# A change to a kernel

A Trainium2 kernel in Tile for eight cores. Each change is traced through the code before it is run; then its result is given, and at the end why.

## The inputs

From the reference program:

~~~python
kernel_name = 'mk_xattn_ffn_d1_seqx_r2_340537'
~~~

The reference program's inputs, by name, type and shape, before any split over the cores:

~~~text
x: bfloat16 [8, 512, 2048]
ctx_4096: bfloat16 [8, 512, 2048]
L0_ffn_W: bfloat16 [2048, 2048]
L0_ffn_bias: bfloat16 [2048]
L0_ffn_A: bfloat16 [16, 16, 2048]
L0_ffn_Bf: bfloat16 [16, 2048, 16]
L0_ffn_coeffs: bfloat16 [16]
L0_ffn_scales: bfloat16 [16]
~~~

## The kernel

This version passes the check below.

~~~python
import numpy as np
import concourse.bass as bass
import concourse.tile as tile
from concourse import mybir
from concourse.libnrt import (
    PhysicalAddress,
    get_dma_mask_from_physical,
    logical_to_physical_core_id,
)
BF = mybir.dt.bfloat16
FH = mybir.dt.float16
F32 = mybir.dt.float32
OP = mybir.AluOpType
ACT = mybir.ActivationFunctionType
ENG = mybir.EngineType
GROUPS = [list(range(8))]
P = 128
CORES = ("core_a", "core_b", "hbm")
def input_shard_spec():
    return {
        "x": (CORES, None, None),
        "ctx_4096": (CORES, None, None),
        "L0_ffn_W": (CORES, None),
        "L0_ffn_Bf": (None, CORES, None),
    }
def _bases():
    s = 1 / np.sqrt(512.0)
    ks = np.concatenate([[256], np.arange(1, 256)])[None, :]
    cyc, odd = 2 * np.pi * ks / 512, 2 * np.pi * (2 * np.arange(256)[None, :] + 1) / 1024
    j = np.arange(256)[:, None]
    h = np.where(j == 0, 0.5, 1.0)
    FC, FS, NC, NS = (s * f(w * (j - 255.5)) for w in (cyc, odd) for f in (np.cos, np.sin))
    KC, KS, KN, KM = (s * f(w * j) * h for w in (cyc, odd) for f in (np.cos, np.sin))
    FC[:, 0] = 0
    KS[:, 0] = 0
    dc = np.zeros((256, 128))
    dc[:, 0] = h[:, 0] / 1024
    last = np.zeros((128, 128))
    last[0, 0] = 0.5
    wr = np.where(ks.T == 256, 1.0, 2.0)
    t = np.arange(256)[None, :] + 0.5
    IC, IS = wr * np.cos(cyc.T * t), -wr * np.sin(cyc.T * t)
    IC[0] = 0
    HC, HS = np.cos(odd.T * t), -np.sin(odd.T * t)
    fold = lambda m: m.reshape(2, 128, -1).transpose(1, 0, 2).reshape(128, -1)
    fwd = np.concatenate([fold(m) for m in (FC, FS, KC, KS, dc)] + [last] + [fold(m) for m in (KN, KM, NC, NS)], 1)
    inv = np.concatenate([fold(m) for m in (IC, IS, IC / 2, IS / 2, HC, HS)], 1)
    eye = np.eye(128)
    eyes = np.concatenate([eye, eye, eye, -eye], 1)
    return (a.astype(np.float16) for a in (fwd, inv, eyes))
def kernel(tc, ins, outs):
    nc = tc.nc
    x, ctx = ins["x"], ins["ctx_4096"]
    W, A, Bf = ins["L0_ffn_W"], ins["L0_ffn_A"], ins["L0_ffn_Bf"]
    out = outs[0]
    fwd_np, inv_np, eyes_np = _bases()
    fwd_d = nc.inline_tensor(fwd_np, name="fwd_basis")
    inv_d = nc.inline_tensor(inv_np, name="inv_basis")
    eyes_d = nc.inline_tensor(eyes_np, name="eyes")
    NFW = fwd_np.shape[1]
    flip_d = nc.dram_tensor("flip", [256, 2048], FH)
    land = nc.dram_tensor("land", [4, 8, P * 2048], BF)
    from contextlib import ExitStack
    with ExitStack() as es:
        pool = lambda name, bufs=1, **k: es.enter_context(tc.sbuf_pool(name=name, bufs=bufs, **k))
        const = pool("const")
        keep = pool("keep")
        small = pool("small", 4)
        mid = pool("mid")
        dbl = pool("dbl", 2)
        tri = pool("tri", 3)
        quad = pool("quad", 4)
        ps = es.enter_context(tc.psum_pool(name="ps", bufs=2))
        xt = keep.tile([P, 4, 2048], BF, name="xt")
        x2 = xt[:].bitcast(FH)
        wall = keep.tile([P, 8, 16, 256], FH, name="wall")
        wmine = keep.tile([P, 16, 256], FH, name="wmine")
        fwd = const.tile([P, NFW], FH, name="fwd")
        inv = const.tile([P, 6, 2, 256], FH, name="inv")
        eyes = const.tile([P, 512], FH, name="eyes")
        vl = const.tile([P, 2048], BF, name="vl")
        eyeb = const.tile([P, P], BF, name="eyeb")
        bt = const.tile([P, 2, 256], FH, name="bt")
        eps = const.tile([P, 1], F32, name="eps")
        junk = const.tile([P, 1], F32, name="junk")
        avg = const.tile([P, P], FH, name="avg")
        mrow = const.tile([P, 256], FH, name="mrow")
        xi = const.tile([P, 2], mybir.dt.int32, name="xi")
        ki = const.tile([P, 2, 4], mybir.dt.int32, name="ki")
        ones = const.tile([1, P], FH, name="ones")
        yi = const.tile([P, 2], mybir.dt.int32, name="yi")
        mv1 = const.tile([P, 4, 2], F32, name="mv1")
        rs1 = const.tile([P, 4], F32, name="rs1")
        wa = wall[:, 0:2].rearrange("p a j o -> p (a j o)").bitcast(BF).rearrange("p (i d) -> p i d", i=4)
        jk = wall[:, 2, 0:8].rearrange("p j o -> p (j o)")
        tt, ts = nc.vector.tensor_tensor, nc.vector.tensor_scalar
        at = bass.IndirectOffsetOnAxis
        order, first_order = ExitStack(), ExitStack()
        order.enter_context(tc.manual_schedule(engines={ENG.PE, ENG.Activation, ENG.DVE}))
        first_order.enter_context(tc.manual_schedule(engines={ENG.Pool, ENG.SP}))
        nc.vector.memset(eps[:], 1e-5)
        nc.vector.memset(avg[:], -1 / 2048.0)
        nc.vector.memset(ones[:], 1.0)
        nc.scalar.activation(junk[:], eps[:], ACT.Sqrt)
        nc.gpsimd.iota(xi[:], pattern=[[-P, 2]], base=511, channel_multiplier=-1)
        for j in range(2):
            nc.sync.dma_start(out=xt[:, j, :], in_=x[0, j * P : (j + 1) * P, :])
            last_x = nc.gpsimd.indirect_dma_start(out=xt[:, 2 + j, :], out_offset=None, in_=x[0], in_offset=at(ap=xi[:, j : j + 1], axis=0))
        nc.gpsimd.iota(ki[:], pattern=[[-P * 4, 2], [1, 4]], base=1020, channel_multiplier=-4)
        nc.gpsimd.iota(yi[:], pattern=[[-P, 2]], base=255, channel_multiplier=-1)
        kts = []
        def load_ctx(c):
            kt = dbl.tile([P, 4, 512], BF, name="kt")
            first = nc.sync.dma_start(out=kt[:, 0:2, :], in_=ctx[0, 255:511, c * 512 : (c + 1) * 512].rearrange("(j p) f -> p j f", p=P))
            for j in range(2):
                nc.gpsimd.indirect_dma_start(
                    out=kt[:, 2 + j, :],
                    out_offset=None,
                    in_=ctx[0].rearrange("r (c f) -> (r c) f", c=4),
                    in_offset=at(ap=ki[:, j, c : c + 1], axis=0),
                )
            nc.sync.dma_start(out=vl[:, c * 512 : (c + 1) * 512], in_=ctx[0, 511, c * 512 : (c + 1) * 512].partition_broadcast(P))
            kts.append(kt)
            return first
        load_ctx(0)
        nc.gpsimd.dma_start(out=fwd[:, 0:2432], in_=fwd_d[:, 0:2432])
        nc.gpsimd.dma_start(out=inv[:, 0:2], in_=inv_d[:, 0:1024].rearrange("p (m t f) -> p m t f", m=2, t=2))
        tc.add_manual_dep(
            load_ctx(1).ins,
            last_x.ins.name,
            mybir.DependencyInfo(mybir.DependencyClass.Sync, mybir.DependencyReason.DATA),
            reason="x first",
        )
        nc.gpsimd.dma_start(out=fwd[:, 2432:NFW], in_=fwd_d[:, 2432:NFW])
        bfl = small.tile([P, 2, 256], BF, name="bfl", bufs=1)
        cw = small.tile([P, 2, 2], BF, name="cw", bufs=1)
        wv = small.tile([P, 2], F32, name="wv", bufs=1)
        def load_weights():
            nc.sync.dma_start(out=eyes[:], in_=eyes_d[:, :])
            nc.sync.dma_start(out=wa[:, 0:2, :], in_=W[:, :].rearrange("(h p) d -> p h d", p=P))
            for h in range(2):
                nc.sync.dma_start(
                    out=bfl[:, h, :].rearrange("p (e r) -> p e r", e=16),
                    in_=Bf[:, h * P : (h + 1) * P, :].rearrange("e o r -> o e r"),
                )
                for i, nm in enumerate(("L0_ffn_coeffs", "L0_ffn_scales")):
                    src = ins[nm][h * 8 : (h + 1) * 8].unsqueeze(1).unsqueeze(2).to_broadcast([8, 16, 1])
                    nc.sync.dma_start(out=cw[:, h, i : i + 1], in_=src)
            nc.sync.dma_start(out=wa[:, 2:4, :], in_=A[:, :, :].rearrange("e r d -> (e r) d").rearrange("(h p) d -> p h d", p=P))
            nc.sync.dma_start(out=inv[:, 2:6], in_=inv_d[:, 1024:3072].rearrange("p (m t f) -> p m t f", m=4, t=2))
        FC, FS, KC, KS, KN, KM, NC, NS = range(8)
        fb = lambda m, t, f: fwd[:, m * 512 + (m >= 4) * 384 + t * 256 + f * P :][:, 0:P]
        IC, IS, GC, GS, HC, HS = range(6)
        vl2 = vl[:].bitcast(FH)
        def dft(dst, m, src, extra=()):
            pt = ps.tile([P, 2, 512], F32, name="dftps", tag="a")
            for f in range(2):
                mms = [(fb(m, t, f), src[:, t, :]) for t in range(2)] + (list(extra) if f == 0 else [])
                for i, (a, b) in enumerate(mms):
                    nc.tensor.matmul(pt[:, f, :], lhsT=a, rhs=b, start=(i == 0), stop=(i == len(mms) - 1))
            nc.scalar.copy(dst, pt[:])
        KF, K, QF, Q, S = ([None] * 4 for _ in range(5))
        def k_fold(c, eng, parts=range(3)):
            cs = slice(c * 512, (c + 1) * 512)
            kt = kts[c]
            if 0 in parts:
                KF[c] = mid.tile([P, 2, 512], FH, name="ke"), kt[:, 0:2, :].bitcast(FH)
            ke, ko = KF[c]
            if 0 in parts:
                eng.tensor_tensor(out=ke[:], in0=kt[:, 0:2, :], in1=kt[:, 2:4, :], op=OP.add)
            if 1 in parts:
                eng.tensor_tensor(out=ko, in0=kt[:, 0:2, :], in1=kt[:, 2:4, :], op=OP.subtract)
            if 2 in parts:
                eng.tensor_tensor(out=ke[:], in0=ke[:], in1=vl2[:, cs].unsqueeze(1).to_broadcast([P, 2, 512]), op=OP.subtract)
        def k_cyc(c):
            ke, ko = KF[c]
            K[c] = kc, ks = tri.tile([P, 4, 512], FH, name="kc"), tri.tile([P, 4, 512], FH, name="ks")
            dft(kc[:, 0:2], KC, ke)
            const_part = [(fwd[:, 2048 + t * P : 2176 + t * P], ke[:, t, :]) for t in range(2)]
            const_part.append((fwd[0:1, 2304:2432], vl2[0:1, c * 512 : (c + 1) * 512]))
            dft(ks[:, 0:2], KS, ko, const_part)
        def k_odd(c):
            (ke, ko), (kc, ks) = KF[c], K[c]
            dft(kc[:, 2:4], KN, ke)
            dft(ks[:, 2:4], KM, ko)
        def q_fold(c):
            cs = slice(c * 512, (c + 1) * 512)
            xn = mid.tile([P, 4, 512], FH, name="xn")
            qe = mid.tile([P, 2, 512], FH, name="qe")
            QF[c] = qe, xn[:, 0:2, :]
            for j in range(4):
                ts(out=xn[:, j, :], in0=xt[:, j, cs], scalar1=mv1[:, j, 0:1], scalar2=rs1[:, j : j + 1], op0=OP.subtract, op1=OP.mult)
            tt(out=qe[:], in0=xn[:, 0:2, :], in1=xn[:, 2:4, :], op=OP.add)
            tt(out=xn[:, 0:2, :], in0=xn[:, 0:2, :], in1=xn[:, 2:4, :], op=OP.subtract)
        def q_dft(c):
            qe, qo = QF[c]
            Q[c] = qc, qs = mid.tile([P, 2, 512], FH, name="qc"), mid.tile([P, 2, 512], FH, name="qs")
            dft(qc[:], FC, qe)
            dft(qs[:], FS, qo)
        def cross(c):
            (qc, qs), (kc, ks) = Q[c], K[c]
            S[c] = s = mid.tile([P, 2, 2, 512], FH, name="S")
            tt(out=s[:, 0], in0=qc[:], in1=kc[:, 0:2], op=OP.mult)
            tt(out=s[:, 1], in0=qc[:], in1=ks[:, 0:2], op=OP.mult)
            tt(out=qc[:], in0=qs[:], in1=ks[:, 0:2], op=OP.mult)
            tt(out=qs[:], in0=qs[:], in1=kc[:, 0:2], op=OP.mult)
            tt(out=s[:, 0], in0=s[:, 0], in1=qc[:], op=OP.add)
            tt(out=s[:, 1], in0=s[:, 1], in1=qs[:], op=OP.subtract)
        scs = {}
        def corr(c, ct):
            cp = ps.tile([P, 2, 256], F32, name="cp", tag="corr")
            for m in range(2):
                for f in range(2):
                    nc.tensor.matmul(cp[:, m, :], lhsT=S[c][:, m, f, ct * P : (ct + 1) * P], rhs=inv[:, IC + m, f, :], start=(f == 0), stop=(f == 1))
            eo = dbl.tile([P, 2, 256], F32, name="eo")
            nc.scalar.copy(eo[:], cp[:])
            sc = quad.tile([P, 2, 257], F32, name="sc")
            scs[c, ct] = sc
            flat = sc[:].rearrange("p a b -> p (a b)")
            pool_tt = nc.gpsimd.tensor_tensor
            pool_tt(out=flat[:, 1:256], in0=eo[:, 0, 0:255], in1=eo[:, 1, 0:255], op=OP.add)
            pool_tt(out=flat[:, 257:512], in0=eo[:, 0, 1:256], in1=eo[:, 1, 1:256], op=OP.subtract)
            pool_tt(out=flat[:, 512:513], in0=eo[:, 0, 255:256], in1=eo[:, 1, 255:256], op=OP.add)
            pool_tt(out=flat[:, 0:1], in0=eo[:, 0, 0:1], in1=eo[:, 1, 0:1], op=OP.subtract)
        wns = {}
        def top(c, cts):
            ws = []
            for ct in cts:
                m8, n8 = small.tile([P, 8], F32, name="m8"), small.tile([P, 8], F32, name="n8")
                nm = small.tile([P, 2], F32, name="nm")
                ex = quad.tile([P, 2, 256], FH, name="ex")
                rest = dbl.tile([P, 2, 256], F32, name="rest")
                wns[c, ct] = ex, nm
                ws.append((scs[c, ct][:, :, 0:256], m8, n8, nm, ex, rest))
            for cp, m8, n8, nm, ex, rest in ws:
                nc.vector.max(out=m8[:], in_=cp)
            for cp, m8, n8, nm, ex, rest in ws:
                ts(out=nm[:, 0:1], in0=m8[:, 0:1], scalar1=-1.0, scalar2=None, op0=OP.mult)
                nc.scalar.activation(ex[:], cp, ACT.Exp, bias=nm[:, 0:1], scale=1.0)
            for cp, m8, n8, nm, ex, rest in ws:
                nc.vector.match_replace(out=rest[:], in_to_replace=m8[:], in_values=cp, imm_value=-3.0e38)
            for cp, m8, n8, nm, ex, rest in ws:
                nc.vector.max(out=n8[:], in_=rest[:])
            for cp, m8, n8, nm, ex, rest in ws:
                nc.vector.scalar_tensor_tensor(out=ex[:], in0=cp, scalar=n8[:, 3:4], in1=ex[:], op0=OP.is_ge, op1=OP.mult, accum_out=nm[:, 1:2])
            for cp, m8, n8, nm, ex, rest in ws:
                nc.vector.reciprocal(nm[:, 1:2], nm[:, 1:2])
        def top_scale(c, ct):
            ex, nm = wns[c, ct]
            nc.scalar.mul(ex[:], ex[:], nm[:, 1:2])
        WF = [None] * 4
        def w_fold(c, ct):
            if ct == 0:
                WF[c] = mid.tile([P, 4, 512], FH, name="wf")
            wn = wns[c, ct][0]
            wp = ps.tile([P, 4, P], F32, name="wp", tag="corr")
            for t in range(2):
                o2 = wp[:, 2 * t : 2 * t + 2, :]
                for h in range(2):
                    nc.tensor.matmul(o2, lhsT=wn[:, h, t * P : (t + 1) * P], rhs=eyes[:, h * 256 : (h + 1) * 256], start=(h == 0), stop=(h == 1))
            nc.scalar.copy(WF[c][:, :, ct * P : (ct + 1) * P], wp[:])
        WS = [None] * 4
        def w_dft(c):
            wfr = WF[c][:].rearrange("p (t e) c -> p e t c", e=2)
            WS[c] = wc, ws = mid.tile([P, 4, 512], FH, name="wc"), mid.tile([P, 4, 512], FH, name="ws")
            dft(wc[:, 0:2], FC, wfr[:, 0])
            dft(ws[:, 0:2], FS, wfr[:, 1])
            dft(wc[:, 2:4], NC, wfr[:, 0])
            dft(ws[:, 2:4], NS, wfr[:, 1])
        PR = [None] * 4
        def conv_mul(c):
            (kc, ks), (wc, ws) = K[c], WS[c]
            pr = mid.tile([P, 4, 512], FH, name="pr")
            PR[c] = pr, kc
            for h in (slice(0, 4),) if c < 2 else (slice(0, 2), slice(2, 4)):
                tt(out=pr[:, h], in0=kc[:, h], in1=wc[:, h], op=OP.mult)
                tt(out=kc[:, h], in0=kc[:, h], in1=ws[:, h], op=OP.mult)
                tt(out=wc[:, h], in0=ks[:, h], in1=wc[:, h], op=OP.mult)
                tt(out=ws[:, h], in0=ks[:, h], in1=ws[:, h], op=OP.mult)
                tt(out=kc[:, h], in0=kc[:, h], in1=wc[:, h], op=OP.subtract)
                tt(out=pr[:, h], in0=pr[:, h], in1=ws[:, h], op=OP.add)
        cvs, evs, uvs = {}, {}, {}
        def conv(c, i):
            t, o = divmod(i, 2)
            re, im = PR[c]
            cv = cvs[c, i] = ps.tile([P, 512], F32, name="cv", tag="conv")
            g, h = ((GC, re), (HS, im)) if o == 0 else ((HC, re), (GS, im))
            mms = [(inv[:, m, f, t * P : (t + 1) * P], src[:, f + (2 if m >= HC else 0), :]) for m, src in (g, h) for f in range(2)]
            if o == 0:
                mms.insert(0, (ones[:], K[c][1][0:1, 0, :]))
            for k, (a, b) in enumerate(mms):
                nc.tensor.matmul(cv[:], lhsT=a, rhs=b, start=(k == 0), stop=(k == len(mms) - 1))
        def conv_out(c, i, eng=None):
            t, o = divmod(i, 2)
            if o == 0:
                evs[c, t] = mid.tile([P, 2, 512], FH, name="ev")
            ev = evs[c, t]
            nc.scalar.copy(ev[:, o, :], cvs[c, i][:])
            if o == 1:
                eng = eng or nc.gpsimd
                uv = uvs[c, t] = mid.tile([P, 2, 512], FH, name="uv")
                eng.tensor_tensor(out=uv[:, 0, :], in0=ev[:, 0, :], in1=ev[:, 1, :], op=OP.add)
                eng.tensor_tensor(out=uv[:, 1, :], in0=ev[:, 0, :], in1=ev[:, 1, :], op=OP.subtract)
        def residual(c, t, eng):
            both = slice(t, t + 3, 2)
            cs = slice(c * 512, (c + 1) * 512)
            eng.tensor_tensor(out=x2[:, both, cs], in0=uvs[c, t][:], in1=xt[:, both, cs], op=OP.add)
        def w_small():
            tt(out=wv[:], in0=cw[:, :, 0], in1=cw[:, :, 1], op=OP.mult)
            for g in range(2):
                pt = ps.tile([P, 2, P], BF, name="pt", tag="conv")
                for h in range(2):
                    nc.tensor.transpose(pt[:, h, :], bfl[:, h, g * P : (g + 1) * P], eyeb[:])
                ts(out=bt[:, g, :].rearrange("p (h q) -> p h q", h=2), in0=pt[:], scalar1=wv[:, g : g + 1], scalar2=None, op0=OP.mult)
        def w_eff(j):
            pw = ps.tile([P, 2, 256], F32, name="pw", tag="conv")
            for k in range(2):
                ds = slice((j + k) * P, (j + k + 1) * P)
                for g in range(2):
                    nc.tensor.matmul(pw[:, k, :], lhsT=wa[:, 2 + g, ds], rhs=bt[:, g, :], start=(g == 0), stop=False)
                for h in range(2):
                    nc.tensor.matmul(pw[:, k, h * P : (h + 1) * P], lhsT=wa[:, h, ds], rhs=eyes[:, 0:P], start=False, stop=(h == 1))
            nc.scalar.copy(wmine[:, j : j + 2, :], pw[:])
        def w_centre():
            pm = ps.tile([P, 256], F32, name="pm", tag="conv")
            for j in range(16):
                nc.tensor.matmul(pm[:], lhsT=avg[:], rhs=wmine[:, j, :], start=(j == 0), stop=(j == 15))
            nc.scalar.copy(mrow[:], pm[:])
            for j in range(0, 16, 4):
                tt(out=wmine[:, j : j + 4, :], in0=wmine[:, j : j + 4, :], in1=mrow[:].unsqueeze(1).to_broadcast([P, 4, 256]), op=OP.add)
        gathers = ExitStack()
        def w_gather():
            cc = gathers.enter_context(tc.collective(replica_groups=GROUPS, shared_outs=[wall[:]], sems=1))
            inc = cc.remote_dma_broadcast_einops(
                wall[:].rearrange("p r j o -> p r (j o)"),
                wmine[:].rearrange("p j o -> p (j o)"),
                remote_sem=cc.sems[0],
                repeat="R p f -> S p R f",
            )
            return lambda: cc.wait_inc(cc.sems[0], inc, acquire=[wall[:]])
        double_last = lambda c: nc.scalar.mul(vl2[:, c * 512 : (c + 1) * 512], vl[:, c * 512 : (c + 1) * 512], 2.0)
        double_last(0)
        sm = small.tile([P, 2], F32, name="sm")
        nc.scalar.activation(jk, xt[:, 2, :], ACT.Square, accum_out=sm[:, 1:2])
        nc.scalar.activation(jk, xt[:, 2, :], ACT.Identity, accum_out=sm[:, 0:1])
        load_weights()
        for j in (0, 1, 3):
            st = small.tile([P, 4, 6], F32, name="st")
            for c in range(4):
                nc.vector.bn_stats(out=st[:, c, :], in_=xt[:, j, c * 512 : (c + 1) * 512])
            nc.vector.bn_aggr(out=mv1[:, j, :], in_=st[:])
        ts(out=sm[:], in0=sm[:], scalar1=1 / 2048.0, scalar2=None, op0=OP.mult)
        nc.vector.tensor_copy(mv1[:, 2, 0:1], sm[:, 0:1])
        tt(out=mv1[:, 2, 1:2], in0=sm[:, 0:1], in1=sm[:, 0:1], op=OP.mult)
        tt(out=mv1[:, 2, 1:2], in0=sm[:, 1:2], in1=mv1[:, 2, 1:2], op=OP.subtract)
        nc.scalar.activation(rs1[:], mv1[:, :, 1], ACT.Sqrt, bias=eps[:], scale=1.0)
        nc.scalar.activation(junk[:], rs1[:, 0:1], ACT.Exp, scale=0.0)
        k_fold(0, nc.vector)
        nc.vector.reciprocal(rs1[:], rs1[:])
        q_fold(0)
        warm = ps.tile([P, 512], F32, name="warm", tag="conv")
        for i in range(32):
            nc.tensor.matmul(warm[:], lhsT=avg[:], rhs=xt[:, i // 12, (i % 4) * 512 : (i % 4 + 1) * 512], start=True, stop=True)
        k_cyc(0)
        q_dft(0)
        double_last(1)
        q_fold(1)
        k_odd(0)
        k_fold(1, nc.vector)
        cross(0)
        k_cyc(1)
        nc.vector.tensor_copy(eyeb[:], eyes[:, 0:P])
        corr(0, 0)
        corr(0, 1)
        load_ctx(2)
        for c in range(4):
            corr(c, 2)
            corr(c, 3)
            if c < 2:
                double_last(c + 2)
                k_fold(c + 2, nc.gpsimd, [0])
            top(c, (0, 1))
            for i in range(2):
                if c > 0:
                    conv(c - 1, i)
                elif i == 0:
                    k_odd(1)
                    load_ctx(3)
                else:
                    q_dft(1)
                    w_small()
            for i in range(2):
                top_scale(c, i)
            if c > 0:
                for i in range(2):
                    conv_out(c - 1, i)
            if c < 2:
                k_fold(c + 2, nc.gpsimd, [1, 2])
            if c == 1:
                w_centre()
                gathered = w_gather()
            top(c, (2, 3))
            for i in range(2):
                w_fold(c, i)
            for i in range(2, 4):
                if c > 0:
                    conv(c - 1, i)
                else:
                    w_eff(4 * i - 8)
                    w_eff(4 * i - 6)
            for i in range(2, 4):
                top_scale(c, i)
            for i in range(2, 4):
                w_fold(c, i)
            if c > 0:
                residual(c - 1, 0, nc.gpsimd)
                for i in range(2, 4):
                    conv_out(c - 1, i)
            if c == 3:
                nc.scalar.activation(junk[:], wns[3, 3][1][:, 1:2], ACT.Sqrt)
            w_dft(c)
            if c < 3:
                cross(c + 1)
            if c < 2:
                q_fold(c + 2)
                k_cyc(c + 2)
            conv_mul(c)
            if c < 3:
                corr(c + 1, 0)
                corr(c + 1, 1)
            if c > 0:
                residual(c - 1, 1, nc.gpsimd)
            if c == 0:
                w_eff(8)
                w_eff(10)
            if c < 2:
                k_odd(c + 2)
                q_dft(c + 2)
            if c == 0:
                w_eff(12)
                w_eff(14)
        first_order.close()
        gathered()
        gathers.close()
        bias = vl
        nc.sync.dma_start(out=bias[:], in_=ins["L0_ffn_bias"][:].partition_broadcast(P))
        xT = lambda l: wmine[:, (l % 2) * 8 : (l % 2) * 8 + 8, :].rearrange("p a (b q) -> p (a b) q", b=2)
        def transp(l, j0, n):
            tp = ps.tile([P, n, P], FH, name="tp", tag="corr")
            for j in range(n):
                nc.tensor.transpose(tp[:, j, :], x2[:, l, (j0 + j) * P : (j0 + j + 1) * P], eyes[:, 0:P])
            nc.scalar.copy(xT(l)[:, j0 : j0 + n, :], tp[:])
        def ffn(fp, l, o0, js, n=1024):
            w = min(n, 512)
            for o in range(0, n, 512):
                r = (o0 + o) // 256
                for j in js:
                    nc.tensor.matmul(
                        fp[:, o // 512, 0:w].rearrange("p (r o) -> p r o", o=256),
                        lhsT=xT(l)[:, j, :],
                        rhs=wall[:, r : r + w // 256, j, :],
                        start=(j == 0),
                        stop=(j == 15),
                    )
        def rstd2(l):
            mv = small.tile([P, 4], F32, name="mv2")
            st = small.tile([P, 4, 6], F32, name="st")
            for c in range(4):
                nc.vector.bn_stats(out=st[:, c, :], in_=x2[:, l, c * 512 : (c + 1) * 512])
            nc.vector.bn_aggr(out=mv[:, 0:2], in_=st[:])
            nc.scalar.activation(mv[:, 3:4], mv[:, 1:2], ACT.Sqrt, bias=eps[:], scale=1.0)
            nc.vector.reciprocal(mv[:, 3:4], mv[:, 3:4])
            return mv
        def add_bias(l):
            tt(out=x2[:, l, :], in0=x2[:, l, :], in1=bias[:], op=OP.add)
        n_ob = [0]
        def finish_cols(cc, fp, mv, l, o0, n, sem):
            ob = mid.tile([P, 2048], BF, name="ob", tag=("wc", "ws")[n_ob[0] % 2])
            n_ob[0] += 1
            os_ = slice(o0, o0 + n)
            nc.vector.scalar_tensor_tensor(out=ob[:, 0:n], in0=fp.rearrange("p a b -> p (a b)")[:, 0:n], scalar=mv[:, 3:4], in1=x2[:, l, os_], op0=OP.mult, op1=OP.add)
            ls = slice(l * P, (l + 1) * P)
            ld = land[l, :, o0 * P : (o0 + n) * P].rearrange("r (p o) -> r p o", p=P)
            for arm in tc.SwitchCoreId([ENG.Pool, ENG.SP], n=128):
                r = arm.logical % 8
                base = arm.logical - r
                phys = lambda q: logical_to_physical_core_id(base + q, arm.node_id_4, trn_type="TRN2")
                if r == 0:
                    if l == 0 and o0 == 0:
                        cc.wait_entry_barrier(synchronizes=[land[:]])
                    tot = sum(bin(get_dma_mask_from_physical(phys(q), arm.pa.phys)).count("1") for q in range(1, 8))
                    nc.sync.dma_start(out=out[0, ls, os_], in_=ob[:, 0:n])
                    cc.wait_inc(sem, tot, acquire=[ld])
                    for q in range(1, 8):
                        nc.sync.dma_start(out=out[q, ls, os_], in_=ld[q])
                else:
                    dp = PhysicalAddress.from_phys(phys(0), node_id=arm.node_id_4)
                    cc.remote_dma(
                        ld[r],
                        ob[:, 0:n],
                        remote_sem=sem,
                        pid=dp.pnc,
                        routing_id=dp.rid,
                        dma_engine_mask=get_dma_mask_from_physical(arm.pa.phys, dp.phys),
                    )
        with tc.collective(replica_groups=GROUPS, shared_outs=[land[:]], sems=10) as cc:
            fps = [ps.tile([P, 2, 512], F32, name="fp", tag="a") for _ in range(2)]
            transp(0, 0, 8)
            transp(0, 8, 4)
            ffn(fps[0], 0, 0, range(12))
            transp(1, 0, 8)
            transp(1, 8, 4)
            ffn(fps[1], 0, 1024, range(12))
            conv(3, 0)
            conv_out(3, 0)
            conv(3, 1)
            conv_out(3, 1, nc.vector)
            residual(3, 0, nc.vector)
            conv(3, 2)
            conv_out(3, 2)
            transp(0, 12, 4)
            conv(3, 3)
            conv_out(3, 3, nc.vector)
            residual(3, 1, nc.vector)
            mv = rstd2(0)
            add_bias(0)
            nc.sync.dma_start(out=flip_d[:, :].rearrange("(t p) d -> p t d", p=P), in_=x2[:, 2:4, :])
            for j in range(2):
                nc.gpsimd.indirect_dma_start(out=x2[:, 2 + j, :], out_offset=None, in_=flip_d[:, :], in_offset=at(ap=yi[:, j : j + 1], axis=0))
            ffn(fps[0], 0, 0, range(12, 16))
            transp(1, 12, 4)
            finish_cols(cc, fps[0][:], mv, 0, 0, 1024, cc.sems[0])
            ffn(fps[1], 0, 1024, range(12, 16))
            finish_cols(cc, fps[1][:], mv, 0, 1024, 1024, cc.sems[1])
            n_sem = 2
            for l in range(1, 4):
                mv = rstd2(l)
                add_bias(l)
                o0 = 0
                for n in (1024, 1024) if l < 3 else (1024, 512, 256, 256):
                    if o0 == 1024 and l < 3:
                        transp(l + 1, 0, 8)
                        transp(l + 1, 8, 8)
                    fp = ps.tile([P, 2, 512], F32, name="fp", tag="a")
                    ffn(fp, l, o0, range(16), n)
                    finish_cols(cc, fp[:], mv, l, o0, n, cc.sems[n_sem])
                    n_sem += 1
                    o0 += n
        order.close()
~~~

## The check

Each version is built for the chip and then run in the instruction-level simulator with its race detector on. The run must end, and the outputs must be finite and agree with the reference within bounds. A version can fail by a data race, a semaphore race, a deadlock, NaN or inf, wrong values, a read of memory that it has not written, or a refusal by the build. The simulator fills memory that was never written with NaN and refuses most reads of bytes that still belong to an earlier tile. Tile gives a tile its slot at its first write; tiles of one tag take their slots in the order in which the code first writes them, while other ready work may be reordered; a deadlock over slots is found when the kernel is built. The race detector takes semaphore waits and drains, with what follows from them, as order. Queue order serves between TensorE's matmuls and transposes, except in the row-tile case below; on another engine it does not order a compute instruction's write after an earlier compute instruction's read, whatever the distance. It also counts as data races, when nothing orders them, two engines on one PSUM bank and 32-partition quadrant, reads included; two matmuls from different row tiles of one tiling mode into one bank and quadrant; and two Pool instructions in which different Q7 cores both read or both write the same 16 partitions, the cores being counted from each operand's start partition. A wait on an engine's compute instruction covers its earlier compute instructions. Most reads of SBUF or PSUM bytes last written under another tensor's name are refused, padding included.

## Change 1, to the kernel above

~~~diff
--- before.py
+++ after.py
@@ -59,17 +59,16 @@
     eyes_d = nc.inline_tensor(eyes_np, name="eyes")
     NFW = fwd_np.shape[1]
     flip_d = nc.dram_tensor("flip", [256, 2048], FH)
-    land = nc.dram_tensor("land", [4, 8, P * 2048], BF)
+    land = nc.dram_tensor("land", [3, 7, P * 1024], BF)
     from contextlib import ExitStack
     with ExitStack() as es:
         pool = lambda name, bufs=1, **k: es.enter_context(tc.sbuf_pool(name=name, bufs=bufs, **k))
         const = pool("const")
         keep = pool("keep")
         small = pool("small", 4)
-        mid = pool("mid")
-        dbl = pool("dbl", 2)
-        tri = pool("tri", 3)
-        quad = pool("quad", 4)
+        mids = ExitStack()
+        mpool = lambda name, bufs: mids.enter_context(tc.sbuf_pool(name=name, bufs=bufs))
+        mid, dbl, tri, quad = mpool("mid", 1), mpool("dbl", 2), mpool("tri", 3), mpool("quad", 4)
         ps = es.enter_context(tc.psum_pool(name="ps", bufs=2))
         xt = keep.tile([P, 4, 2048], BF, name="xt")
         x2 = xt[:].bitcast(FH)
@@ -84,7 +83,6 @@
         eps = const.tile([P, 1], F32, name="eps")
         junk = const.tile([P, 1], F32, name="junk")
         avg = const.tile([P, P], FH, name="avg")
-        mrow = const.tile([P, 256], FH, name="mrow")
         xi = const.tile([P, 2], mybir.dt.int32, name="xi")
         ki = const.tile([P, 2, 4], mybir.dt.int32, name="ki")
         ones = const.tile([1, P], FH, name="ones")
@@ -92,6 +90,7 @@
         mv1 = const.tile([P, 4, 2], F32, name="mv1")
         rs1 = const.tile([P, 4], F32, name="rs1")
         wa = wall[:, 0:2].rearrange("p a j o -> p (a j o)").bitcast(BF).rearrange("p (i d) -> p i d", i=4)
+        mrow = wall[:, 3, 0, :]
         jk = wall[:, 2, 0:8].rearrange("p j o -> p (j o)")
         tt, ts = nc.vector.tensor_tensor, nc.vector.tensor_scalar
         at = bass.IndirectOffsetOnAxis
@@ -132,7 +131,7 @@
             reason="x first",
         )
         nc.gpsimd.dma_start(out=fwd[:, 2432:NFW], in_=fwd_d[:, 2432:NFW])
-        bfl = small.tile([P, 2, 256], BF, name="bfl", bufs=1)
+        bfl = wall[:, 3, 2:4, :].bitcast(BF)
         cw = small.tile([P, 2, 2], BF, name="cw", bufs=1)
         wv = small.tile([P, 2], F32, name="wv", bufs=1)
         def load_weights():
@@ -152,19 +151,26 @@
         fb = lambda m, t, f: fwd[:, m * 512 + (m >= 4) * 384 + t * 256 + f * P :][:, 0:P]
         IC, IS, GC, GS, HC, HS = range(6)
         vl2 = vl[:].bitcast(FH)
-        def dft(dst, m, src, extra=()):
-            pt = ps.tile([P, 2, 512], F32, name="dftps", tag="a")
+        def dft(dst, m, src, extra=(), tag="a"):
+            if tag == "a":
+                pt = ps.tile([P, 2, 512], F32, name="dftps", tag="a")
+                out = [pt[:, 0, :], pt[:, 1, :]]
+            else:
+                out = [ps.tile([P, 512], F32, name="dftps1", tag=tag)[:] for _ in range(2)]
             for f in range(2):
                 mms = [(fb(m, t, f), src[:, t, :]) for t in range(2)] + (list(extra) if f == 0 else [])
                 for i, (a, b) in enumerate(mms):
-                    nc.tensor.matmul(pt[:, f, :], lhsT=a, rhs=b, start=(i == 0), stop=(i == len(mms) - 1))
-            nc.scalar.copy(dst, pt[:])
+                    nc.tensor.matmul(out[f], lhsT=a, rhs=b, start=(i == 0), stop=(i == len(mms) - 1))
+                if tag != "a":
+                    nc.scalar.copy(dst[:, f, :], out[f])
+            if tag == "a":
+                nc.scalar.copy(dst, pt[:])
         KF, K, QF, Q, S = ([None] * 4 for _ in range(5))
         def k_fold(c, eng, parts=range(3)):
             cs = slice(c * 512, (c + 1) * 512)
             kt = kts[c]
             if 0 in parts:
-                KF[c] = mid.tile([P, 2, 512], FH, name="ke"), kt[:, 0:2, :].bitcast(FH)
+                KF[c] = dbl.tile([P, 2, 512], FH, name="ke"), kt[:, 0:2, :].bitcast(FH)
             ke, ko = KF[c]
             if 0 in parts:
                 eng.tensor_tensor(out=ke[:], in0=kt[:, 0:2, :], in1=kt[:, 2:4, :], op=OP.add)
@@ -185,8 +191,8 @@
             dft(ks[:, 2:4], KM, ko)
         def q_fold(c):
             cs = slice(c * 512, (c + 1) * 512)
-            xn = mid.tile([P, 4, 512], FH, name="xn")
-            qe = mid.tile([P, 2, 512], FH, name="qe")
+            xn = dbl.tile([P, 4, 512], FH, name="xn")
+            qe = dbl.tile([P, 2, 512], FH, name="qe")
             QF[c] = qe, xn[:, 0:2, :]
             for j in range(4):
                 ts(out=xn[:, j, :], in0=xt[:, j, cs], scalar1=mv1[:, j, 0:1], scalar2=rs1[:, j : j + 1], op0=OP.subtract, op1=OP.mult)
@@ -263,10 +269,11 @@
         def w_dft(c):
             wfr = WF[c][:].rearrange("p (t e) c -> p e t c", e=2)
             WS[c] = wc, ws = mid.tile([P, 4, 512], FH, name="wc"), mid.tile([P, 4, 512], FH, name="ws")
+            other = "a" if c < 3 else "conv"
             dft(wc[:, 0:2], FC, wfr[:, 0])
-            dft(ws[:, 0:2], FS, wfr[:, 1])
+            dft(ws[:, 0:2], FS, wfr[:, 1], tag=other)
             dft(wc[:, 2:4], NC, wfr[:, 0])
-            dft(ws[:, 2:4], NS, wfr[:, 1])
+            dft(ws[:, 2:4], NS, wfr[:, 1], tag=other)
         PR = [None] * 4
         def conv_mul(c):
             (kc, ks), (wc, ws) = K[c], WS[c]
@@ -325,9 +332,10 @@
             pm = ps.tile([P, 256], F32, name="pm", tag="conv")
             for j in range(16):
                 nc.tensor.matmul(pm[:], lhsT=avg[:], rhs=wmine[:, j, :], start=(j == 0), stop=(j == 15))
-            nc.scalar.copy(mrow[:], pm[:])
+            nc.scalar.copy(mrow, pm[:])
             for j in range(0, 16, 4):
-                tt(out=wmine[:, j : j + 4, :], in0=wmine[:, j : j + 4, :], in1=mrow[:].unsqueeze(1).to_broadcast([P, 4, 256]), op=OP.add)
+                eng = nc.gpsimd if j == 12 else nc.vector
+                eng.tensor_tensor(out=wmine[:, j : j + 4, :], in0=wmine[:, j : j + 4, :], in1=mrow.unsqueeze(1).to_broadcast([P, 4, 256]), op=OP.add)
         gathers = ExitStack()
         def w_gather():
             cc = gathers.enter_context(tc.collective(replica_groups=GROUPS, shared_outs=[wall[:]], sems=1))
@@ -338,6 +346,24 @@
                 repeat="R p f -> S p R f",
             )
             return lambda: cc.wait_inc(cc.sems[0], inc, acquire=[wall[:]])
+        xT = lambda l: wmine[:, (l % 2) * 8 : (l % 2) * 8 + 8, :].rearrange("p a (b q) -> p (a b) q", b=2)
+        def transp(l, j0, n):
+            tp = ps.tile([P, n, P], FH, name="tp", tag="corr")
+            for j in range(n):
+                nc.tensor.transpose(tp[:, j, :], x2[:, l, (j0 + j) * P : (j0 + j + 1) * P], eyes[:, 0:P])
+            nc.scalar.copy(xT(l)[:, j0 : j0 + n, :], tp[:])
+        def ffn(fp, l, o0, js, n=1024):
+            w = min(n, 512)
+            for o in range(0, n, 512):
+                r = (o0 + o) // 256
+                for j in js:
+                    nc.tensor.matmul(
+                        fp[:, o // 512, 0:w].rearrange("p (r o) -> p r o", o=256),
+                        lhsT=xT(l)[:, j, :],
+                        rhs=wall[:, r : r + w // 256, j, :],
+                        start=(j == 0),
+                        stop=(j == 15),
+                    )
         double_last = lambda c: nc.scalar.mul(vl2[:, c * 512 : (c + 1) * 512], vl[:, c * 512 : (c + 1) * 512], 2.0)
         double_last(0)
         sm = small.tile([P, 2], F32, name="sm")
@@ -364,21 +390,24 @@
         k_cyc(0)
         q_dft(0)
         double_last(1)
+        k_fold(1, nc.vector)
         q_fold(1)
+        cross(0)
         k_odd(0)
-        k_fold(1, nc.vector)
-        cross(0)
         k_cyc(1)
         nc.vector.tensor_copy(eyeb[:], eyes[:, 0:P])
-        corr(0, 0)
-        corr(0, 1)
+        for i in range(4):
+            corr(0, i)
         load_ctx(2)
         for c in range(4):
-            corr(c, 2)
-            corr(c, 3)
             if c < 2:
                 double_last(c + 2)
                 k_fold(c + 2, nc.gpsimd, [0])
+            if c == 3:
+                gathered()
+                gathers.close()
+                fps = [ps.tile([P, 2, 512], F32, name="fp", tag="a")]
+                transp(0, 0, 8)
             top(c, (0, 1))
             for i in range(2):
                 if c > 0:
@@ -394,18 +423,22 @@
             if c > 0:
                 for i in range(2):
                     conv_out(c - 1, i)
+            if 0 < c < 3:
+                q_dft(c + 1)
+            if c == 1:
+                for j in range(8, 16, 2):
+                    w_eff(j)
+            if c == 3:
+                ffn(fps[0], 0, 0, range(8))
             if c < 2:
                 k_fold(c + 2, nc.gpsimd, [1, 2])
-            if c == 1:
-                w_centre()
-                gathered = w_gather()
             top(c, (2, 3))
             for i in range(2):
                 w_fold(c, i)
             for i in range(2, 4):
                 if c > 0:
                     conv(c - 1, i)
-                else:
+                if c == 0:
                     w_eff(4 * i - 8)
                     w_eff(4 * i - 6)
             for i in range(2, 4):
@@ -423,45 +456,25 @@
                 cross(c + 1)
             if c < 2:
                 q_fold(c + 2)
+            if c < 3:
+                corr(c + 1, 0)
+                corr(c + 1, 1)
+            if c == 1:
+                w_centre()
+                gathered = w_gather()
+            if c < 2:
                 k_cyc(c + 2)
             conv_mul(c)
             if c < 3:
-                corr(c + 1, 0)
-                corr(c + 1, 1)
+                corr(c + 1, 2)
+                corr(c + 1, 3)
             if c > 0:
                 residual(c - 1, 1, nc.gpsimd)
-            if c == 0:
-                w_eff(8)
-                w_eff(10)
             if c < 2:
                 k_odd(c + 2)
-                q_dft(c + 2)
-            if c == 0:
-                w_eff(12)
-                w_eff(14)
         first_order.close()
-        gathered()
-        gathers.close()
         bias = vl
         nc.sync.dma_start(out=bias[:], in_=ins["L0_ffn_bias"][:].partition_broadcast(P))
-        xT = lambda l: wmine[:, (l % 2) * 8 : (l % 2) * 8 + 8, :].rearrange("p a (b q) -> p (a b) q", b=2)
-        def transp(l, j0, n):
-            tp = ps.tile([P, n, P], FH, name="tp", tag="corr")
-            for j in range(n):
-                nc.tensor.transpose(tp[:, j, :], x2[:, l, (j0 + j) * P : (j0 + j + 1) * P], eyes[:, 0:P])
-            nc.scalar.copy(xT(l)[:, j0 : j0 + n, :], tp[:])
-        def ffn(fp, l, o0, js, n=1024):
-            w = min(n, 512)
-            for o in range(0, n, 512):
-                r = (o0 + o) // 256
-                for j in js:
-                    nc.tensor.matmul(
-                        fp[:, o // 512, 0:w].rearrange("p (r o) -> p r o", o=256),
-                        lhsT=xT(l)[:, j, :],
-                        rhs=wall[:, r : r + w // 256, j, :],
-                        start=(j == 0),
-                        stop=(j == 15),
-                    )
         def rstd2(l):
             mv = small.tile([P, 4], F32, name="mv2")
             st = small.tile([P, 4, 6], F32, name="st")
@@ -473,77 +486,79 @@
             return mv
         def add_bias(l):
             tt(out=x2[:, l, :], in0=x2[:, l, :], in1=bias[:], op=OP.add)
-        n_ob = [0]
-        def finish_cols(cc, fp, mv, l, o0, n, sem):
-            ob = mid.tile([P, 2048], BF, name="ob", tag=("wc", "ws")[n_ob[0] % 2])
-            n_ob[0] += 1
+        transp(0, 8, 4)
+        ffn(fps[0], 0, 0, range(8, 12))
+        transp(1, 0, 8)
+        transp(1, 8, 4)
+        fps.append(ps.tile([P, 2, 512], F32, name="fp", tag="a"))
+        ffn(fps[1], 0, 1024, range(12))
+        conv(3, 0)
+        conv_out(3, 0)
+        conv(3, 1)
+        conv_out(3, 1, nc.vector)
+        residual(3, 0, nc.vector)
+        conv(3, 2)
+        conv_out(3, 2)
+        transp(0, 12, 4)
+        conv(3, 3)
+        conv_out(3, 3, nc.vector)
+        residual(3, 1, nc.vector)
+        nc.sync.dma_start(out=flip_d[:, :].rearrange("(t p) d -> p t d", p=P), in_=x2[:, 2:4, :])
+        for j in range(2):
+            nc.gpsimd.indirect_dma_start(out=x2[:, 2 + j, :], out_offset=None, in_=flip_d[:, :], in_offset=at(ap=yi[:, j : j + 1], axis=0))
+        mids.close()
+        fin = pool("fin", 1, reuse_waits="tile")
+        pieces = [(l, o0, 1024) for l in range(3) for o0 in (0, 1024)] + [(3, 0, 1024), (3, 1024, 512), (3, 1536, 256), (3, 1792, 256)]
+        lands = []
+        for k, (l, o0, n) in enumerate(pieces):
+            if k < 3:
+                lands.append(land[k].rearrange("r (p o) -> p r o", p=P))
+            else:
+                lands.append(fin.tile([P, 7, n], BF, name=f"land{k}")[:])
+        def finish_cols(cc, k, fp, mv):
+            l, o0, n = pieces[k]
+            ob = fin.tile([P, 1024], BF, name="ob", bufs=4)
             os_ = slice(o0, o0 + n)
             nc.vector.scalar_tensor_tensor(out=ob[:, 0:n], in0=fp.rearrange("p a b -> p (a b)")[:, 0:n], scalar=mv[:, 3:4], in1=x2[:, l, os_], op0=OP.mult, op1=OP.add)
             ls = slice(l * P, (l + 1) * P)
-            ld = land[l, :, o0 * P : (o0 + n) * P].rearrange("r (p o) -> r p o", p=P)
+            ld = lands[k]
             for arm in tc.SwitchCoreId([ENG.Pool, ENG.SP], n=128):
                 r = arm.logical % 8
                 base = arm.logical - r
                 phys = lambda q: logical_to_physical_core_id(base + q, arm.node_id_4, trn_type="TRN2")
                 if r == 0:
-                    if l == 0 and o0 == 0:
-                        cc.wait_entry_barrier(synchronizes=[land[:]])
+                    if k == 0:
+                        cc.wait_entry_barrier(synchronizes=[land[:]] + lands[3:])
                     tot = sum(bin(get_dma_mask_from_physical(phys(q), arm.pa.phys)).count("1") for q in range(1, 8))
                     nc.sync.dma_start(out=out[0, ls, os_], in_=ob[:, 0:n])
-                    cc.wait_inc(sem, tot, acquire=[ld])
-                    for q in range(1, 8):
-                        nc.sync.dma_start(out=out[q, ls, os_], in_=ld[q])
+                    cc.wait_inc(cc.sems[k], tot, acquire=[ld])
+                    nc.sync.dma_start(out=out[1:8, ls, os_].rearrange("r p o -> p r o"), in_=ld)
                 else:
                     dp = PhysicalAddress.from_phys(phys(0), node_id=arm.node_id_4)
                     cc.remote_dma(
-                        ld[r],
+                        ld[:, r - 1, :],
                         ob[:, 0:n],
-                        remote_sem=sem,
+                        remote_sem=cc.sems[k],
                         pid=dp.pnc,
                         routing_id=dp.rid,
                         dma_engine_mask=get_dma_mask_from_physical(arm.pa.phys, dp.phys),
                     )
-        with tc.collective(replica_groups=GROUPS, shared_outs=[land[:]], sems=10) as cc:
-            fps = [ps.tile([P, 2, 512], F32, name="fp", tag="a") for _ in range(2)]
-            transp(0, 0, 8)
-            transp(0, 8, 4)
-            ffn(fps[0], 0, 0, range(12))
-            transp(1, 0, 8)
-            transp(1, 8, 4)
-            ffn(fps[1], 0, 1024, range(12))
-            conv(3, 0)
-            conv_out(3, 0)
-            conv(3, 1)
-            conv_out(3, 1, nc.vector)
-            residual(3, 0, nc.vector)
-            conv(3, 2)
-            conv_out(3, 2)
-            transp(0, 12, 4)
-            conv(3, 3)
-            conv_out(3, 3, nc.vector)
-            residual(3, 1, nc.vector)
-            mv = rstd2(0)
-            add_bias(0)
-            nc.sync.dma_start(out=flip_d[:, :].rearrange("(t p) d -> p t d", p=P), in_=x2[:, 2:4, :])
-            for j in range(2):
-                nc.gpsimd.indirect_dma_start(out=x2[:, 2 + j, :], out_offset=None, in_=flip_d[:, :], in_offset=at(ap=yi[:, j : j + 1], axis=0))
-            ffn(fps[0], 0, 0, range(12, 16))
-            transp(1, 12, 4)
-            finish_cols(cc, fps[0][:], mv, 0, 0, 1024, cc.sems[0])
-            ffn(fps[1], 0, 1024, range(12, 16))
-            finish_cols(cc, fps[1][:], mv, 0, 1024, 1024, cc.sems[1])
-            n_sem = 2
-            for l in range(1, 4):
-                mv = rstd2(l)
-                add_bias(l)
-                o0 = 0
-                for n in (1024, 1024) if l < 3 else (1024, 512, 256, 256):
-                    if o0 == 1024 and l < 3:
-                        transp(l + 1, 0, 8)
-                        transp(l + 1, 8, 8)
+        with tc.collective(replica_groups=GROUPS, shared_outs=[land[:]] + lands[3:], sems=len(pieces)) as cc:
+            mv = None
+            for k, (l, o0, n) in enumerate(pieces):
+                if o0 == 0:
+                    mv = rstd2(l)
+                    add_bias(l)
+                if l == 0:
+                    fp = fps[k]
+                    ffn(fp, l, o0, range(12, 16))
+                else:
                     fp = ps.tile([P, 2, 512], F32, name="fp", tag="a")
                     ffn(fp, l, o0, range(16), n)
-                    finish_cols(cc, fp[:], mv, l, o0, n, cc.sems[n_sem])
-                    n_sem += 1
-                    o0 += n
+                if k == 0:
+                    transp(1, 12, 4)
+                elif o0 == 0 and l < 3:
+                    transp(l + 1, 0, 8)
+                    transp(l + 1, 8, 8)
+                finish_cols(cc, k, fp[:], mv)
         order.close()
~~~

### Trace

1. The hunks, in order.
   - `land` shrinks to `[3, 7, P * 1024]`.
   - `mid`, `dbl`, `tri`, `quad` move onto a separate stack `mids`.
   - `mrow` becomes `wall[:, 3, 0, :]`, and `bfl` becomes `wall[:, 3, 2:4, :]`.
   - `dft` gains a `tag`. `ke`, `xn`, `qe` go from one buffer to two.
   - `w_dft(3)` puts its `ws` halves on PSUM tag "conv".
   - `w_centre` gives one add to Pool.
   - `transp` and `ffn` move up. The start of the pipeline and the loop body are reordered.
   - At c=3 the gather wait, `transp(0, 0, 8)` and part of `ffn` come early.
   - After the loop, `mids.close()` is followed by pool `fin` with landing tiles for pieces 3 to 9 and `ob`. Piece logic and `finish_cols` are rewritten.

2. SBUF space before `mids` closes, in bytes per partition with 32-byte rounding.
   - `keep`: 16384 + 65536 + 8192 = 90112.
   - `const`: 8960 + 6144 + 1024 + 4096 + 256 + 1024 + 256 + 256, plus seven small tiles at 32, gives 22240.
   - `small`: 1088.
   - `mid`: 28672. `dbl`: 32768. `tri`: 24576. `quad`: 4 × 2080 + 4096 = 12416.
   - The total is 211872. The Trainium skill gives about 208 KiB usable, so about 1,000 remain. The moved `mrow` and `bfl` pay for part of the 8192 added.
   - `fin`: 4 × 14336 + 7168 + 2 × 3584 + 4 × 2048 = 79872, inside the 98432 freed.

3. Do the new views of `wall` overlap live data? `wa` is rows 0 and 1, `jk` is row 2, `mrow` is row 3 slice 0, and `bfl` is row 3 slices 2 and 3. All are disjoint and keep the name `wall`. `bfl` is written by the DMA in `load_weights` and read in `w_small` at c=0. `mrow` is written by `nc.scalar.copy(mrow, pm[:])` before the four adds.
   Can a peer's broadcast land on `mrow` too early? `shared_outs=[wall[:]]` is entered after `w_centre`, so those accesses precede it in the code. The same declaration covers `wa`, whose last reads (`w_eff(8)` to `w_eff(14)`) now come at c=1, still before `w_centre`.

4. The Pool add at j=12 reads and writes SBUF only, on `wmine[:, 12:16]`, while DVE handles slices 0 to 11. Pool has no PSUM operand here. The broadcast reads all of `wmine`, so Tile waits on both engines.

5. Reordered projections. `cross(1)` at c=0 needs `Q[1]` (mid c=0) and `K[1]` from the prologue. `cross(2)` at c=1 needs `q_dft(2)`, now mid c=1 from the fold at the end of c=0, and `k_cyc(2)` at the end of c=0. `cross(3)` at c=2 needs `q_dft(3)`, mid c=2, and `k_cyc(3)`, end of c=1. Each producer precedes. `qc` has one buffer: `q_dft(2)` overwrites after `cross(1)`, and `q_dft(3)` after `cross(2)`.

6. Slots for the rest.
   - `S` has one buffer: `cross(1)` comes after `corr(0, 0..3)`, and later `corr(c, 2..3)` are issued at the end of iteration c−1.
   - `sc` has four: `corr(1, 0)` reuses the slot last read by `top(0, (0, 1))`, and `corr(1, 2)` follows `top(0, (2, 3))`.
   - `ke(2)` takes `ke(0)`'s slot after `k_odd(0)`; `ke(3)` takes `ke(1)`'s after `k_odd(1)`.
   - `kc(3)` needs `K[0]` free: `conv(0, 2)` and `conv(0, 3)` precede `k_cyc(3)` in c=1.
   - `kt(2)` needs `k_odd(0)`, which is earlier than `load_ctx(2)`. No cycle appears.

7. PSUM at c=3. Tags "a" (2 slots of 2 banks), "corr" (2) and "conv" (2) use 8 banks. `fps[0]` takes an "a" slot at its first matmul, in `ffn(fps[0], 0, 0, range(8))`, and holds it to piece 0. Do the `w_dft(3)` tiles then starve? Only the two `wc` transforms use "a"; each is evacuated by `nc.scalar.copy(dst, pt[:])` and can use the other slot from the free pool. The `ws` transforms take both "conv" slots after `conv_out(2, 2)` and `conv_out(2, 3)`. The second pair waits for the copies of the first, issued inside `dft`. `fps[1]` then takes the freed "a" slot. It closes.

8. Is the split accumulation sound? `start=(j == 0)` fires once per 512-column bank, and `stop` at j=15. Groups from other tiles lie in other banks, so nothing clears these bits in between, as the Trainium skill's PSUM page requires for an open group.

9. Early `transp(0, 0, 8)` reads `x2[:, 0, 0:1024]`, columns of c=0 and 1. `residual(0, 0, ...)` was issued at c=1 and `residual(1, 0, ...)` at c=2. It writes `wmine[:, 0:4]`, the broadcast's source, after `gathered()` and `gathers.close()`. `transp(0, 8, 4)` needs `residual(2, 0)` at c=3, and `transp(0, 12, 4)` follows `residual(3, 0)`. The Pool wait at c=3 depends on sends issued by peers at c=1, so no loop forms.

10. Tail order. Piece 2 (l=1, columns 0) runs `ffn` on `wmine[:, 8:16]`, then `transp(2)` writes `wmine[:, 0:8]`, whose l=0 readers were pieces 0 and 1. Piece 3 still reads the other half. Piece 4 writes `transp(3)` into `wmine[:, 8:16]` after piece 3's matmuls. `add_bias(2)` at piece 4 follows `transp(2)`; `add_bias(3)` at piece 6 follows `transp(3)`. The flip DMA reads `x2[:, 2:4]` before the indirect loads replace it, and Tile tracks both.

11. Landing shapes and counts. There are 10 pieces and `sems=len(pieces)`. For k<3, `land[k]` of `[7, P*1024]` becomes `[P, 7, 1024]`; tiles have `[P, 7, n]`. Sender r writes `ld[:, r - 1, :]`, slots 0 to 6, and core 0 stores `out[1:8, ...]` as `r p o -> p r o`, matching. Each piece has its own semaphore, waited to the full `tot` before the store.

12. May a peer write a landing tile while core 0 still uses the old `mid` bytes? `shared_outs=[land[:]] + lands[3:]` and `synchronizes=[land[:]] + lands[3:]` name every tile landing, and the collective opens after all uses of the closed pools. `reuse_waits="tile"` keeps waits per tile on the reused bytes. How the ready signal takes those waits is not printed. `ob` has four slots, each reused only after its DMA readers are released. On cores 1 to 7 the landing tiles are not read.

13. No fault was found. The riskiest new access is the remote write into `fin` tiles placed over freed pool bytes; the two lists naming `lands[3:]` cover it. The tight space sum also fits. The forecast is a pass, with the remaining doubt on the unseen handling of that reuse.

Verdict before the run: it passes the check (chance of passing: 77 in 100).

### Result

The version passed the check.

## Why change 1 passed

A near version deadlocked:

~~~text
concourse.bass_interp.DeadlockException: Deadlock detected!
Tile pw_821 (needed by I-822, InstMatmult from kernel.py::327) is waiting for a slot of tag 'conv' of pool 'ps' (bufs=2); all of that tag's slots are held by cv_790, cv_816.
If the tiles on a line above must be live at the same time, raise bufs= for their tag or give some of them another tag.
Core 0, ins I-823, InstMatmult from kernel.py::327 deadlocked waiting for instruction I-822, InstMatmult from kernel.py::327 to start in instruction I-823
Core 0, ins I-824, InstMatmult from kernel.py::329 deadlocked waiting for instruction I-823, InstMatmult from kernel.py::327 to start in instruction I-824
[cut]
~~~

From that version to this one:

~~~diff
--- before.py
+++ after.py
@@ -426,4 +426,7 @@
             if 0 < c < 3:
                 q_dft(c + 1)
+            if c == 1:
+                for j in range(8, 16, 2):
+                    w_eff(j)
             if c == 3:
                 ffn(fps[0], 0, 0, range(8))
@@ -436,7 +439,7 @@
                 if c > 0:
                     conv(c - 1, i)
-                if c < 2:
-                    w_eff(8 * c + 4 * i - 8)
-                    w_eff(8 * c + 4 * i - 6)
+                if c == 0:
+                    w_eff(4 * i - 8)
+                    w_eff(4 * i - 6)
             for i in range(2, 4):
                 top_scale(c, i)
~~~

`conv` and `w_eff` share PSUM tag "conv", which has two slots. The place where the near version broke is c=1, to which the change moves `w_eff(8)` to `w_eff(14)`. A cv tile is held until `conv_out` copies it, and `conv_out(0, 2)` and `conv_out(0, 3)` come only after the `conv` loop.

In the near version that loop ran `conv(0, 2)`, `w_eff(8)`, `w_eff(10)`, `conv(0, 3)`, then `w_eff(12)`. Both slots were then held by cv tiles. The message shows exactly this shape: tile pw_821, needed by I-822, waits while cv_790 and cv_816 hold the tag. These are the cv tiles of `conv(0, 2)` and `conv(0, 3)`, since `w_eff(12)` is the first `w_eff` call of that version that follows two cv tiles that are not yet copied. PE and Activation keep code order under `manual_schedule`, and the freeing copies stand later than the copy inside the blocked `w_eff`.

Here `for j in range(8, 16, 2):` stands after `conv_out(0, 0)` and `conv_out(0, 1)` and before `conv(0, 2)`. No cv tile is live, and each pw tile is freed by its own `nc.scalar.copy(wmine[:, j : j + 2, :], pw[:])`. At c=0 the loop holds no cv. The rule, that when all of a tag's slots are held one must be freed by work that the fixed engine order does not place behind the waiting tile's own instructions, follows from the message and that code order.

The trace in hindsight. The forecast was right. Steps 5 to 7 carried it, by placing producers and slot holders in code order, but step 7 tested tag "conv" only at c=3. The deciding spot, the four `w_eff` calls at c=1, got only a remark about `wa` in step 3.
Step 9 is false: "The Pool wait at c=3". `cc.wait_inc` without `block_collective=True` executes nothing here; later accesses of `wall` wait for the count.
The space sums of step 2 recompute. Step 12 left open how the ready signal follows the reuse of freed bytes; it rested on lines not printed, and the pass settles that for the simulator only; no chip run is shown.

To carry over. When calls that allocate from a small PSUM tag are moved within a fixed engine order, list which tiles of that tag are still unevacuated at the new place and check that they leave enough slots for the moved calls, or that the copies freeing them do not stand behind the moved calls' own work.
